# A change to a kernel

A Trainium2 kernel in raw Bass. Each change is traced through the code before it is run; then its result is given, and at the end why.

## The inputs

From the reference program:

~~~python
kernel_name = 'mk_cond_resid_d4_seqx_r4_8c9947'
~~~

The reference program's inputs, by name, type and shape:

~~~text
x: float32 [16, 256, 256]
cond_1024: float32 [16, 256]
L0_cond_position: float32 [256, 4, 2]
L0_cond_mod_w: float32 [256, 768]
L0_cond_mod_b: float32 [768]
L0_cond_w_qkv: float32 [256, 768]
L0_cond_w_out: float32 [256, 256]
L0_cond_q_norm_w: float32 [16]
L0_cond_k_norm_w: float32 [16]
L1_cond_W_f: float32 [256, 256]
L1_cond_b_f: float32 [256]
L1_cond_W_i: float32 [256, 256]
L1_cond_b_i: float32 [256]
L1_cond_W_h: float32 [256, 256]
L1_cond_b_h: float32 [256]
L2_cond_gate_w: float32 [768, 4]
L2_cond_gate_b: float32 [4]
L2_cond_time_w: float32 [256, 8]
L2_cond_time_b: float32 [8]
L2_cond_ew1: float32 [4, 256, 1024]
L2_cond_eb1: float32 [4, 1024]
L2_cond_ew2: float32 [4, 1024, 256]
L2_cond_eb2: float32 [4, 256]
L2_cond_sw1: float32 [256, 1024]
L2_cond_sb1: float32 [1024]
L2_cond_sw2: float32 [1024, 256]
L2_cond_sb2: float32 [256]
L3_cond_Wx: float32 [256, 256]
L3_cond_Wh: float32 [256, 256]
L3_cond_b: float32 [256]
~~~

## The kernel

This version passes the check below. Parts that the changes do not touch are left out, as marked.

~~~python
import concourse.bass as bass
from concourse import mybir
from collections import namedtuple
from contextlib import ExitStack
P = 128
B, T, D = 16, 256, 256
DC = D // P
TC = T // P
HEADS, HD = 16, 16
HP = HEADS // 2
SLOT = 64
NE, F = 4, 1024
# ... lines 13 to 15 left out
SMALL = [("mod_b", 6), ("b_f", 2), ("b_i", 2), ("b_h", 2), ("eb1", NE * FC), ("sb1", FC), ("eb2", NE * DC),
         ("sb2", DC), ("rnn_b", DC), ("cond", DC * B), ("qk_w", 2 * HD), ("gate_b", NE), ("time_b", 2 * NE),
# ... lines 18 to 26 left out
    def __init__(self, eng, sem, base=0):
        self.eng, self.sem, self.base, self.n, self.last = eng, sem, base, 0, None
    def op(self, ins, sem=None, value=None):
# ... lines 30 to 36 left out
    def link(self, ins, sem=None, value=None):
# ... lines 38 to 68 left out
def build(nc, x_tok, x_dm, small_in, mod_w, w_qkv, w_out, w_fih, ew1, ew2, sw1, sw2, wx, wh, out):
# ... lines 70 to 72 left out
    def sb(stack, name, shape, dt=fp32):
        return stack.enter_context(nc.sbuf_tensor(name, shape, dt))
    def ps(stack, name, shape):
        return stack.enter_context(nc.psum_tensor(name, shape, fp32))
    def sem(stack, name):
        return stack.enter_context(nc.semaphore(name))
    with hold:
# ... lines 80 to 87 left out
        def vec(name, a=None, z=None):
            at = SMALL_AT[name]
            width = dict(SMALL)[name]
            return small[:, at + (a or 0):at + (width if z is None else z)]
# ... lines 92 to 98 left out
def attention(nc, env):
    fp32, fp32r, ALU, ACT, AX = (env[k] for k in ("fp32", "fp32r", "ALU", "ACT", "AX"))
    sb, ps, sem, vec = (env[k] for k in ("sb", "ps", "sem", "vec"))
    XT, small, ident, silu, eps8 = (env[k] for k in ("XT", "small", "ident", "silu", "eps8"))
    int32 = mybir.dt.int32
    st = ExitStack()
    with st:
# ... lines 106 to 143 left out
        pA = ps(st, "pA", [P, 512])
        pR = [ps(st, f"pR{k}", [P, 2, 512]) for k in range(ROT_BANKS)]
        pO = ps(st, "pO", [P, 512])
# ... lines 147 to 216 left out
        def _(sp):
# ... lines 218 to 251 left out
        def _(pool):
# ... lines 253 to 328 left out
        def _(act):
            act.wait_ge(small_in_s, 16)
            nc.scalar.activation(sig[:].rearrange("p c b -> p (c b)"), vec("cond"), ACT.Sigmoid).then_inc(sig_ready, 1)
            nc.scalar.preload_act_table_set("natural_log_exp_and_others")
            def root(b):
# ... lines 334 to 338 left out
                nc.scalar.activation(rs[:], var[:], ACT.Ln, bias=eps6[:, 0:1], scale=1.0 / HD).then_inc(ln_ready, 1)
                act.wait_ge(ln_ready, b + 1)
                nc.scalar.activation(rs[:], rs[:], ACT.Exp, scale=-0.5).then_inc(rs_ready, 1)
            def modulate(b):
# ... lines 343 to 346 left out
                for c in range(DC):
                    i = nc.scalar.activation(hT[:, b % 3, c], pA[:, c * T:(c + 1) * T], ACT.Identity,
                                             bias=modT[:, c, bass.ds(b, 1)], scale=modT[:, DC + c, bass.ds(b, 1)])
# ... lines 350 to 517 left out
        def _(dve):
            s = Steps(dve, dve_step)
            def inverse_root(s, dst, v, tmp):
                s.link(nc.vector.tensor_scalar(dst.bitcast(int32), v.bitcast(int32), -0.5, float(0x5f3759df), ALU.mult, ALU.add))
                s.link(nc.vector.tensor_scalar(v, v, -0.5, None, ALU.mult))
                yield
                for _ in range(3):
                    s.link(nc.vector.tensor_tensor(tmp, dst, dst, ALU.mult))
                    s.link(nc.vector.tensor_tensor(tmp, tmp, v, ALU.mult))
                    yield
                    s.link(nc.vector.scalar_tensor_tensor(out=dst, in0=tmp, scalar=1.5, in1=dst, op0=ALU.add, op1=ALU.mult))
            def token_norms(a, z):
# ... lines 530 to 538 left out
                for _ in inverse_root(s, rstd[:, n0:n1], v, nmr[:, n0:n1]):
# ... lines 540 to 544 left out
            nc.vector.tensor_tensor(silu[:].rearrange("p c b -> p (c b)"), sig[:].rearrange("p c b -> p (c b)"),
                                    vec("cond"), ALU.mult).then_inc(silu_ready, 1)
# ... lines 547 to 556 left out
            s.link(nc.vector.tensor_tensor(modT[:], pR[1][:, 0, 0:3 * DC * B].rearrange("p (m b) -> p m b", b=B),
                                           vec("mod_b").unsqueeze(2).broadcast_to([P, 3 * DC, B]), ALU.add))
# ... lines 559 to 564 left out
            w2 = vec("qk_w").rearrange("p (q e) -> p q e", q=2)
            pos = vec("pos").rearrange("p (t j i) -> p t j i", t=TC, i=2)
# ... lines 567 to 707 left out
        def _(pe):
# ... lines 709 to 938 left out
def recurrence(nc, env, att):
    fp32, ALU, ACT = (env[k] for k in ("fp32", "ALU", "ACT"))
    sem, vec = (env[k] for k in ("sem", "vec"))
    XT, eps8, wfih = (env[k] for k in ("XT", "eps8", "wfih_sb"))
    st, xn, pA, pR, pO, free = (att[k] for k in ("st", "xn", "pA", "pR", "pO", "free"))
    N = 2 * T
    E = EARLY_UNITS
    room = xn[:].rearrange("p b t d -> p (b t d)")
    fg, ig, total, inv, keep, first, hid = (room[:, 2 * N * n:2 * N * (n + 1)].rearrange("p (q n) -> p q n", q=2) for n in range(7))
    after = room[:, 14 * N:14 * N + 2 * (T + 1)].rearrange("p (q n) -> p q n", q=2)
    early_zeros = room[:, 14 * N + 2 * (T + 1):14 * N + 2 * (T + 1) + T]
# ... lines 950 to 952 left out
        sem(st, n) for n in ("constant", "h_products", "in_open", "forget_open", "summed", "inverse", "in_normed", "normed", "kept",
                             "new_ready", "hid_ready"))
    i_products, f_products, log_ready, seed_ready, refined, sums_ready, after_ready, first_ready, first_added, hid_added = (
        sem(st, n) for n in ("i_products", "f_products", "log_ready", "seed_ready", "refined", "sums_ready", "after_ready",
                             "first_ready", "first_added", "hid_added"))
    h0 = vec("cond").rearrange("p (c b) -> p c b", c=DC)
# ... lines 959 to 996 left out
    def open_input(act, n):
# ... lines 998 to 1003 left out
        nc.scalar.activation(ig[:, q], bank(n, "i"), ACT.Sigmoid, bias=vec("b_i", u, u + 1)).then_inc(in_open, 1)
    def open_forget(act, n):
# ... lines 1006 to 1011 left out
        nc.scalar.activation(fg[:, q], bank(n, "f"), ACT.Sigmoid, bias=vec("b_f", u, u + 1)).then_inc(forget_open, 1)
    def logarithm(act, n):
        act.wait_ge(summed, n + 1)
        nc.scalar.activation(bank(n, "i"), total[:, n % 2], ACT.Ln, bias=eps8[:, 0:1]).then_inc(log_ready, 1)
# ... lines 1016 to 1018 left out
    def keep_of(act, n):
# ... lines 1020 to 1024 left out
        nc.scalar.activation(keep[:, q], fg[:, q], ACT.Identity, bias=eps8[:, 0:1], scale=-1.0).then_inc(kept, 1)
# ... lines 1026 to 1068 left out
    def new_info(dve, n):
# ... lines 1070 to 1074 left out
        nc.vector.scalar_tensor_tensor(out=new(n), in0=bank(n, "h"), scalar=vec("b_h", u, u + 1), in1=ig[:, q],
# ... lines 1076 to 1109 left out
CH = 16
NCH = T // CH
# ... lines 1112 to 1114 left out
FIRST = 2
def experts(nc, env):
    fp32, fp32r, ALU, ACT, AX = (env[k] for k in ("fp32", "fp32r", "ALU", "ACT", "AX"))
    sb, ps, sem, vec = (env[k] for k in ("sb", "ps", "sem", "vec"))
# ... lines 1119 to 1124 left out
    st = ExitStack()
    with st:
# ... lines 1127 to 1134 left out
        y0 = room[:, 0:DC * FIRST * T].rearrange("p (c n) -> p c n", c=DC)
# ... lines 1136 to 1147 left out
        with ExitStack() as routed:
# ... lines 1149 to 1158 left out
            earlier = sb(routed, "earlier", [P, NE, NE])
# ... lines 1160 to 1174 left out
            ph = [ps(routed, f"ph{q}", [P, 512]) for q in range(RING)]
            py = [ps(routed, f"py{q}", [P, DC, 512]) for q in range(2)]
# ... lines 1177 to 1186 left out
            def _(sp):
                sp.wait_ge(gate_mm, 1)
                for dst, src in ((wx_sb, "wx"), (wh_sb, "wh")):
# ... lines 1190 to 1197 left out
            def _(pool):
# ... lines 1199 to 1206 left out
            def _(act):
                def first_gelu(f):
# ... lines 1209 to 1211 left out
                    nc.scalar.activation(g_first[:, f % 2], ph[f % RING][:, 0:FIRST * T], ACT.Gelu_apprx_tanh,
                                         bias=vec("sb1", f, f + 1)).then_inc(gelu_first, 1)
# ... lines 1214 to 1222 left out
                nc.scalar.copy(y0, py[0][:, :, 0:FIRST * T]).then_inc(y_kept, 1)
                for t in range(TICKS):
# ... lines 1225 to 1228 left out
                    nc.scalar.activation(g[:, t % RING], ph[t % RING][:, 0:T], ACT.Gelu_apprx_tanh, bias=b1[:, n, f:f + 1]).then_inc(gelu_done, 1)
            @block.vector
            def _(dve):
# ... lines 1232 to 1243 left out
                s.op(nc.vector.tensor_tensor(prod, agg[:].rearrange("p n c b -> p (n c) b").unsqueeze(3).broadcast_to([P, 3 * DC, B, NE]),
                                             vec("gate_w").rearrange("p (k e) -> p k e", e=NE).unsqueeze(2).broadcast_to([P, 3 * DC, B, NE]),
                                             ALU.mult))
                nc.vector.tensor_tensor(prod2, silu[:].unsqueeze(3).broadcast_to([P, DC, B, 2 * NE]),
                                        vec("time_w").rearrange("p (k e) -> p k e", e=2 * NE).unsqueeze(2).broadcast_to([P, DC, B, 2 * NE]),
                                        ALU.mult).then_inc(gate_in, 1)
                dve.wait_ge(gate_mm, 1)
                s.op(nc.vector.tensor_tensor(lg[:], pgate.rearrange("p (b e) -> p b e", e=NE),
                                             vec("gate_b").unsqueeze(1).broadcast_to([P, B, NE]), ALU.add))
                s.link(nc.vector.tensor_tensor(md[:], ptime.rearrange("p (b e) -> p b e", e=2 * NE),
                                               vec("time_b").unsqueeze(1).broadcast_to([P, B, 2 * NE]), ALU.add))
# ... lines 1255 to 1278 left out
                s.op(nc.vector.tensor_tensor(
                    prod3, pairs.unsqueeze(2).broadcast_to([P, JOBS, FC, NE]),
                    vec("eb1").rearrange("p (e f) -> p f e", f=FC).unsqueeze(1).broadcast_to([P, JOBS, FC, NE]), ALU.mult))
# ... lines 1282 to 1289 left out
                def coefficients():
# ... lines 1291 to 1296 left out
                    yield
# ... lines 1298 to 1303 left out
                    yield
                    for n in range(4):
                        for k, seen in enumerate(KEPT):
# ... lines 1307 to 1309 left out
                            for c in range(DC):
                                bias = vec("eb2", e * DC + c, e * DC + c + 1)
                                if n == 0:
                                    s.op(nc.vector.tensor_scalar(bt[:, c, :, k], we[:, :, e], bias, vec("sb2", c, c + 1), ALU.mult, ALU.add))
                                else:
                                    s.op(nc.vector.scalar_tensor_tensor(out=bt[:, c, :, k], in0=we[:, :, e], scalar=bias,
                                                                        in1=bt[:, c, :, k], op0=ALU.mult, op1=ALU.add))
                        s.fence()
                        yield
# ... lines 1319 to 1357 left out
            def _(pe):
                def first_up(f):
                    if f >= RING:
                        pe.wait_ge(gelu_first, f - RING + 1)
                    for k in range(DC):
                        i = nc.tensor.matmul(ph[f % RING][:, 0:FIRST * T], raw1[:, k, f * P:(f + 1) * P], XT[:, k, :, 0:FIRST * CH],
                                             start=(k == 0), stop=(k == DC - 1))
                    i.then_inc(up_first, 1)
                def first_down(f):
                    pe.wait_ge(gelu_first, f + 1)
                    for m in range(DC):
                        i = nc.tensor.matmul(py[0][:, m, 0:FIRST * T], raw2[:, f, m * P:(m + 1) * P], g_first[:, f % 2],
                                             start=(f == 0), stop=(f == FC - 1))
                    i.then_inc(down_first, 1)
                pe.wait_ge(env["shared_in"], 32)
                for f in range(EARLY):
                    first_up(f)
                    if f >= 2:
                        first_down(f - 2)
                pe.wait_ge(gate_in, 1)
                pe.wait_ge(tables, 1)
                for k in range(3 * DC):
                    nc.tensor.matmul(pgate, ones[:], prod[:, k].rearrange("p b e -> p (b e)"), start=(k == 0), stop=(k == 3 * DC - 1))
                for k in range(DC):
                    i = nc.tensor.matmul(ptime, ones[:], prod2[:, k].rearrange("p b e -> p (b e)"), start=(k == 0), stop=(k == DC - 1))
                i.then_inc(gate_mm, 1)
                for f in range(EARLY, FC + 2):
                    if f < FC:
                        first_up(f)
                    first_down(f - 2)
                pe.wait_ge(exp_in, 1)
                def up(t):
                    n, f = t // FC, t % FC
                    if t >= RING:
                        pe.wait_ge(gelu_done, t - RING + 1)
                    if f == 0:
                        pe.wait_ge(x_split, n // TOP + 1)
                    if f % (FC // 2) == 0:
                        pe.wait_ge(w_in[0][2 * f // FC][n % 2], 16 * (n // 2 + 1))
                    dst = ph[t % RING][:, 0:T]
                    for k in range(DC):
                        whi, wlo = (w1[:, n % 2, v, k, f * P:(f + 1) * P] for v in range(2))
                        hi, lo = xhi[:, k, n // TOP], xlo[:, k, n // TOP]
                        nc.tensor.matmul(dst, whi, hi, start=(k == 0), stop=False)
                        nc.tensor.matmul(dst, whi, lo, start=False, stop=False)
                        i = nc.tensor.matmul(dst, wlo, hi, start=False, stop=(k == DC - 1))
                    i.then_inc(up_done, 1)
                def down(t):
                    n, f = t // FC, t % FC
                    pe.wait_ge(lo_done, t + 1)
                    if f % (FC // 2) == 0:
                        pe.wait_ge(w_in[1][2 * f // FC][n % 2], 16 * (n // 2 + 1))
                    if t == 0:
                        pe.wait_ge(y_kept, 1)
                    if f == 0 and n >= 2:
                        pe.wait_ge(y_added, n - 1)
                    hi, lo = ghi[:, t % RING], glo[:, t % RING]
                    for m in range(DC):
                        whi, wlo = (w2[:, n % 2, v, f, m * P:(m + 1) * P] for v in range(2))
                        dst = py[n % 2][:, m, 0:T]
                        nc.tensor.matmul(dst, whi, hi, start=(f == 0), stop=False)
                        nc.tensor.matmul(dst, whi, lo, start=False, stop=False)
                        i = nc.tensor.matmul(dst, wlo, hi, start=False, stop=(f == FC - 1))
                    i.then_inc(down_done, 1)
                for t in range(TICKS + 2):
                    if t < TICKS:
                        up(t)
                    if t >= 2:
                        down(t - 2)
        shared_and_rnn(nc, env, locals())
def shared_and_rnn(nc, env, ex):
    fp32, fp32r, ALU, ACT = (env[k] for k in ("fp32", "fp32r", "ALU", "ACT"))
    sb, ps, sem, vec = (env[k] for k in ("sb", "ps", "sem", "vec"))
    XT, out = env["XT"], env["out"]
    xhi, xlo, raw1, raw2, wx, wh = (ex[k] for k in ("xhi", "xlo", "raw1", "raw2", "wx_sb", "wh_sb"))
    N = B * CH
    QD = 4
    QW = P // QD
    RING = 3
    PAIRS = T // 2
    KEEP = 4
    st = ExitStack()
    with st:
        hs = sb(st, "hs", [P, 2, CH, DC, 2 * B])
        preT = sb(st, "preT", [P, 2, DC * 2 * B])
        xc = sb(st, "xc", [P, 2, DC, CH, B])
        staged = sb(st, "staged", [P, 2, CH, DC, B])
        row1 = sb(st, "row1", [P, 2 * B])
        g = sb(st, "gs", [P, KEEP, N])
        xf = sb(st, "xf", [P, 2, DC, B, CH])
        ph = [ps(st, f"phs{q}", [P, 512]) for q in range(RING)]
# ... lines 1449 to 1454 stand in the diff
            sem(st, n) for n in ("zeroed", "row1_set", "h_ready", "step_done", "pre_ready", "half_added", "x_ready"))
        xf_ready, up_ok, gelu_ok, down_ok = (sem(st, n) for n in ("xf_ready", "up_ok", "gelu_ok", "down_ok"))
        staged_done, out_done = ([sem(st, f"{n}{s}") for s in range(2)] for n in ("staged_done", "out_done"))
        block = st.enter_context(nc.Block())
# ... lines 1459 to 1465 stand in the diff
                    if n < FC:
                        for k in range(DC):
                            yield 2, (("up", c, n) if k == DC - 1 else None)
# ... lines 1469 to 1474 stand in the diff
            while left > 0:
                size, what = next(item, (left, None))
# ... lines 1477 to 1483 stand in the diff
            for m in range(DC):
                adds_in[ended["down", c, FC - 1] + 1 + m].append((c, m))
        def half(k):
            return slice(B * (k % 2), B * (k % 2) + B)
# ... lines 1488 to 1493 stand in the diff
                for c in range(DC):
                    for j in range(QD):
                        i = nc.tensor.matmul(dst[QW * j:QW * (j + 1)], prev[:, c], quad(wh[:, c], j), start=False, stop=(c == DC - 1), skip_group_check=True)
                i.then_inc(step_done, 1)
            def drive(p):
                c, s, at = 2 * p // CH, 2 * p // CH % 2, 2 * p % CH
                pe.wait_ge(x_ready, c + 1)
                dst = steps[p % 2].rearrange("p (k q) -> p k q", q=QW)
                pe.wait_ge(bias_set, p + 1)
                for k in range(DC):
                    for j in range(QD):
                        nc.tensor.matmul(dst[QW * j:QW * (j + 1)], xc[:, s, k, at:at + 2].rearrange("p t b -> p (t b)"), quad(wx[:, k], j),
                                         start=False, stop=False, skip_group_check=True)
            def strips(dst, weights, moving, start, stop):
                for j in range(QD):
                    i = nc.tensor.matmul(dst[QW * j:QW * (j + 1)], weights[:, QW * j:QW * (j + 1)], moving, start=start, stop=stop)
                return i
            def ffn(c):
                pe.wait_ge(xf_ready, c - FIRST + 1)
                for n in range(FC + 2):
                    if n < FC:
                        pe.wait_ge(gelu_ok, FC * (c - FIRST) + n + 1)
                        for k in range(DC):
                            i = strips(ph[n % RING][:, 0:N], raw1[:, k, n * P:(n + 1) * P], xf[:, c % 2, k], k == 0, k == DC - 1)
                            if k == DC - 1:
                                i.then_inc(up_ok, 1)
                            yield
                    if n >= 2:
                        f = n - 2
                        pe.wait_ge(gelu_ok, FC * (c - FIRST) + f + RING + 1)
                        if f == 0 and c > FIRST:
                            pe.wait_ge(x_ready, c)
                        for m in range(DC):
                            i = strips(py[:, m, 0:N], raw2[:, f, m * P:(m + 1) * P], g[:, f % KEEP], f == 0, f == FC - 1)
# ... lines 1528 to 1536 stand in the diff
            for half_pair in steps:
                dst = half_pair.rearrange("p (k q) -> p k q", q=QW)
                for j in range(QD):
                    i = nc.tensor.matmul(dst[QW * j:QW * (j + 1)], row1[:], quad(vec("rnn_b_row"), j), start=True, stop=True, skip_group_check=True)
                i.then_inc(bias_rows, 1)
# ... lines 1542 to 1548 stand in the diff
        @block.scalar
        def _(act):
            def recur(k):
                q, s, at = k // CH // 2, k // CH % 2, k % CH
                act.wait_ge(pre_ready, k + 1)
                if k % CH == 0 and k < 2 * CH:
                    act.wait_ge(zeroed, 2 + s)
                if at == 0:
                    act.wait_ge(staged_done[s], 2 * PRIMED + 2 * q)
                nc.scalar.activation(hs[:, s, at, :, half(at + 1)], preT[:, k % 2].rearrange("p (c b) -> p c b", c=DC)[:, :, half(k)],
                                     ACT.Tanh).then_inc(h_ready, 1)
            for k in range(T):
                recur(k)
                for c, f in gelus_in[k]:
                    act.wait_ge(up_ok, FC * (c - FIRST) + f + 1)
# ... lines 1564 to 1569 stand in the diff
                dve.wait_ge(zeroed, 1)
                nc.vector.tensor_copy(hs[:, 1, CH - 1, :, half(0)], vec("cond").rearrange("p (c b) -> p c b", c=DC)).then_inc(h_ready, 1)
                dve.wait_ge(bias_rows, 2)
                nc.vector.tensor_copy(bias_tile[:], steps[1]).then_inc(bias_kept, 1)
                dve.wait_ge(bias_kept, 1)
                for p in range(2):
                    nc.vector.tensor_copy(steps[p], bias_tile[:]).then_inc(bias_set, 1)
            def recur(k):
                dve.wait_ge(step_done, k + 1)
# ... lines 1579 to 1585 stand in the diff
                    if c >= FIRST:
                        dve.wait_ge(down_ok, FC * (c + 1 - FIRST) + KEEP)
                    dve.wait_ge(staged_done[s], 2 * PRIMED + 2 * (c // 2))
                y = py[:, m, 0:N].rearrange("p (b t) -> p b t", b=B)
                if c < FIRST:
                    y = ex["y0"][:, m].rearrange("p (b t) -> p b t", b=B)[:, :, CH * c:CH * (c + 1)]
                nc.vector.tensor_tensor(xc[:, s, m].rearrange("p t b -> p b t"), XT[:, m, :, CH * c:CH * (c + 1)],
                                        y, ALU.add).then_inc(half_added if m == 0 else x_ready, 1)
            for m in range(DC):
                add_x(0, m)
            bias_of_state()
            for k in range(T):
                recur(k)
                if k in (1, 3):
                    add_x(1, k // 2)
                for c, m in adds_in[k]:
                    add_x(c, m)
        @block.gpsimd
        def _(pool):
            nc.gpsimd.memset(row1[:], 0.0).then_inc(row1_set, 1)
            nc.gpsimd.memset(hs[:, 1, CH - 1], 0.0).then_inc(zeroed, 1)
            pool.wait_ge(row1_set, 1)
            nc.gpsimd.memset(row1[0:1, :], 1.0).then_inc(row1_set, 1)
            nc.gpsimd.memset(hs[:, 0], 0.0).then_inc(zeroed, 1)
            def whole_x(c):
                if c >= FIRST + 2:
                    pool.wait_ge(up_ok, FC * (c - 1 - FIRST))
                at = slice(CH * c, CH * (c + 1))
                nc.gpsimd.tensor_tensor(xf[:, c % 2], xhi[:, :, :, at].bitcast(fp32), xlo[:, :, :, at].bitcast(fp32), ALU.add).then_inc(xf_ready, 1)
            def stage(c):
                s = c % 2
                pool.wait_ge(h_ready, CH * (c + 1) + 1)
                pool.wait_ge(out_done[s], 16 * PRIMED + 16 * (c // 2))
                for e in range(2):
                    nc.gpsimd.tensor_tensor(staged[:, s, e::2], xc[:, s, :, e::2].rearrange("p c t b -> p t c b"),
                                            hs[:, s, e::2, :, half(e + 1)], ALU.add).then_inc(staged_done[s], 1)
            whole_x(FIRST)
            nc.gpsimd.memset(hs[:, 1, 0:CH - 1], 0.0).then_inc(zeroed, 1)
            whole_x(FIRST + 1)
            for c in range(NCH):
                stage(c)
                if c + FIRST + 2 < NCH:
                    whole_x(c + FIRST + 2)
        @block.sync
        def _(sp):
            for s in range(2):
                sp.sem_inc(staged_done[s], 2 * PRIMED)
                sp.sem_inc(out_done[s], 16 * PRIMED)
            sp.sem_inc(gelu_ok, RING)
            sp.sem_inc(down_ok, KEEP)
            def send(q, s):
                sp.wait_ge(staged_done[s], 2 * PRIMED + 2 * q + 2)
                sp.dma_start(out[bass.ds(2 * q + s, 1)].rearrange("o p n -> p (o n)"), staged[:, s].rearrange("p t c b -> p (t c b)"))\
                    .then_inc(out_done[s], 16)
            with sp.Fori(0, NCH // 2) as i:
                send(i, 0)
                send(i, 1)
            for s in range(2):
                sp.wait_ge(out_done[s], 16 * PRIMED + 16 * (NCH // 2))
_INS = ["x_tok", "x_dm", "small", "mod_w", "w_qkv", "w_out", "w_fih", "ew1", "ew2", "sw1", "sw2", "wx", "wh"]
def kernel(x, cond_1024, L0_cond_position, L0_cond_mod_w, L0_cond_mod_b, L0_cond_w_qkv, L0_cond_w_out,
           L0_cond_q_norm_w, L0_cond_k_norm_w, L1_cond_W_f, L1_cond_b_f, L1_cond_W_i, L1_cond_b_i, L1_cond_W_h,
           L1_cond_b_h, L2_cond_gate_w, L2_cond_gate_b, L2_cond_time_w, L2_cond_time_b, L2_cond_ew1, L2_cond_eb1,
           L2_cond_ew2, L2_cond_eb2, L2_cond_sw1, L2_cond_sb1, L2_cond_sw2, L2_cond_sb2, L3_cond_Wx, L3_cond_Wh,
           L3_cond_b):
    import numpy as np
    import concourse.bacc as bacc
    from concourse import mybir as mb
    from concourse.bass_utils import run_bass_kernel_spmd
    def columns(v):
        return np.reshape(np.asarray(v), (-1, P)).T
    def rows(w):
        w = np.asarray(w)
        return w.reshape(-1, P, w.shape[-1]).transpose(1, 0, 2).reshape(P, -1)
    def everywhere(*vs):
        v = np.concatenate([np.ravel(np.asarray(v)) for v in vs])
        return np.broadcast_to(v, (P, v.size))
    parts = {
        "mod_b": columns(L0_cond_mod_b), "b_f": columns(L1_cond_b_f), "b_i": columns(L1_cond_b_i),
        "b_h": columns(L1_cond_b_h), "eb1": columns(L2_cond_eb1), "sb1": columns(L2_cond_sb1),
        "eb2": columns(L2_cond_eb2), "sb2": columns(L2_cond_sb2), "rnn_b": columns(L3_cond_b),
# ... lines 1667 to 1671 left out
    arrays = {
        "x_tok": xs, "x_dm": xs.transpose(2, 0, 1), "small": np.concatenate([parts[n] for n, _ in SMALL], axis=1),
        "mod_w": L0_cond_mod_w, "w_qkv": L0_cond_w_qkv, "w_out": L0_cond_w_out,
        "w_fih": np.concatenate([np.asarray(w).T for w in (L1_cond_W_f, L1_cond_W_i, L1_cond_W_h)], axis=1),
        "ew1": L2_cond_ew1, "ew2": L2_cond_ew2, "sw1": L2_cond_sw1, "sw2": L2_cond_sw2, "wx": L3_cond_Wx, "wh": L3_cond_Wh,
# ... lines 1677 to 1680 left out
    out = nc.dram_tensor("out_dm", (NCH, P, DC * B * CH), mb.dt.float32, kind="ExternalOutput").ap()
    build(nc, *args, out)
    r = run_bass_kernel_spmd(nc, [{"in_" + n: a for n, a in arrays.items()}], core_ids=[0])
    o = np.asarray(r.results[0]["out_dm"]).reshape(NCH, P, CH, DC, B)
    return np.ascontiguousarray(o.transpose(4, 0, 2, 3, 1).reshape(B, T, D))
~~~

## The check

Each version is built for the chip and then run in the instruction-level simulator with its race detector on. The run must end, and the outputs must be finite and agree with the reference within bounds. A version can fail by a data race, a semaphore race, a deadlock, NaN or inf, wrong values, a read of memory that it has not written, or a refusal by the build. The simulator fills memory that was never written with NaN and refuses most reads of bytes that still belong to an earlier tile. The race detector takes semaphore waits and drains, with what follows from them, as order. Queue order serves between TensorE's matmuls and transposes, except in the row-tile case below; on another engine it does not order a compute instruction's write after an earlier compute instruction's read, whatever the distance. It also counts as data races, when nothing orders them, two engines on one PSUM bank and 32-partition quadrant, reads included; two matmuls from different row tiles of one tiling mode into one bank and quadrant; and two Pool instructions in which different Q7 cores both read or both write the same 16 partitions, the cores being counted from each operand's start partition. A wait on an engine's compute instruction covers its earlier compute instructions. Most reads of SBUF or PSUM bytes last written under another tensor's name are refused, padding included.

## Change 1, to the kernel above

~~~diff
--- before.py
+++ after.py
@@ -1449,6 +1449,9 @@
         py = ps(st, "pys", [P, DC, 512])
         pr = [ps(st, f"pr{q}", [P, 512]) for q in range(2)]
         steps = [t[:, 0:DC * QW] for t in pr]
+        drv = sb(st, "drv", [P, 2, CH // 2, DC * QW])
+        pd = ps(st, "pds", [P, DC, N])
+        drive_ok, drv_ready = sem(st, "drive_ok"), sem(st, "drv_ready")
         bias_tile = sb(st, "bias_tile", [P, DC * QW])
         bias_rows, bias_kept, bias_set = (sem(st, n) for n in ("bias_rows", "bias_kept", "bias_set"))
         zeroed, row1_set, h_ready, step_done, pre_ready, half_added, x_ready = (
@@ -1459,7 +1462,7 @@
         def quad(w, j):
             return w.rearrange("p (k q) -> p k q", q=P)[:, :, QW * j:QW * (j + 1)]
         def quota(k):
-            return 3 if k >= 4 * CH and k % 4 == 2 else 4
+            return 5 if k % 2 else 4
         def order():
             for c in range(FIRST, NCH):
                 for n in range(FC + 2):
@@ -1469,6 +1472,16 @@
                     if n >= 2:
                         for m in range(DC):
                             yield 2, (("down", c, n - 2) if m == DC - 1 else None)
+                    if n == (3 if c == FIRST else 2):
+                        for d in range(1 if c == FIRST else c - 1, c):
+                            for m in range(DC):
+                                for k in range(DC):
+                                    yield 2, (("drive", d, m) if k == DC - 1 else None)
+            for n in range(3):
+                yield 4, ("pause", n, 0)
+            for m in range(DC):
+                for k in range(DC):
+                    yield 2, (("drive", NCH - 1, m) if k == DC - 1 else None)
         counts, ended, left, item = [0] * T, {}, 0, order()
         for k in range(T):
             left += quota(k)
@@ -1477,7 +1490,10 @@
                 left -= size
                 counts[k] += 1
                 ended[what] = k
-        gelus_in, adds_in = ({k: [] for k in range(T)} for _ in range(2))
+        gelus_in, adds_in, drives_in = ({k: [] for k in range(T)} for _ in range(3))
+        for c in range(1, NCH):
+            for m in range(DC):
+                drives_in[ended["drive", c, m]].append((c, m))
         for c in range(FIRST, NCH):
             for f in range(FC):
                 gelus_in[ended["up", c, f]].append((c, f))
@@ -1488,6 +1504,8 @@
         @block.tensor
         def _(pe):
             def recur(k):
+                if k % 2 == 0 and k >= CH:
+                    pe.wait_ge(bias_set, k // 2 + 1)
                 pe.wait_ge(h_ready, k + 1)
                 prev = hs[:, (k - 1) // CH % 2, (k - 1) % CH]
                 dst = steps[k // 2 % 2].rearrange("p (k q) -> p k q", q=QW)
@@ -1528,9 +1546,25 @@
                             if m == DC - 1:
                                 i.then_inc(down_ok, 1)
                             yield
+                    if n == (3 if c == FIRST else 2):
+                        for d in range(1 if c == FIRST else c - 1, c):
+                            yield from drive_of_chunk(d)
+            def drive_of_chunk(c):
+                pe.wait_ge(x_ready, c + 1)
+                if c > 1:
+                    pe.wait_ge(drv_ready, DC * (c - 1))
+                for m in range(DC):
+                    for k in range(DC):
+                        i = strips(pd[:, m], wx[:, k, m * P:(m + 1) * P], xc[:, c % 2, k].rearrange("p t b -> p (t b)"), k == 0, k == DC - 1)
+                        if k == DC - 1:
+                            i.then_inc(drive_ok, 1)
+                        yield
             def all_ffn():
                 for c in range(FIRST, NCH):
                     yield from ffn(c)
+                for _ in range(3):
+                    yield
+                yield from drive_of_chunk(NCH - 1)
             pe.wait_ge(ex["wxh_in"], 32)
             work = all_ffn()
             pe.wait_ge(row1_set, 2)
@@ -1542,7 +1576,7 @@
             drive(0)
             for k in range(T):
                 recur(k)
-                if k % 2 == 0 and k // 2 + 1 < PAIRS:
+                if k % 2 == 0 and k + 2 < CH:
                     drive(k // 2 + 1)
                 for _ in range(counts[k]):
                     next(work, None)
@@ -1564,6 +1598,12 @@
                     act.wait_ge(down_ok, FC * (c - FIRST) + f + 1)
                     nc.scalar.activation(g[:, f % KEEP], ph[f % RING][:, 0:N], ACT.Gelu_apprx_tanh,
                                          bias=vec("sb1", f, f + 1)).then_inc(gelu_ok, 1)
+                for c, m in drives_in[k]:
+                    act.wait_ge(drive_ok, DC * (c - 1) + m + 1)
+                    if c > 2:
+                        act.wait_ge(bias_set, CH // 2 * (c - 1))
+                    nc.scalar.activation(drv[:, c % 2, :, QW * m:QW * (m + 1)], pd[:, m].rearrange("p (t b) -> p t b", b=QW),
+                                         ACT.Identity, bias=vec("rnn_b", m, m + 1)).then_inc(drv_ready, 1)
         @block.vector
         def _(dve):
             def bias_of_state():
@@ -1579,7 +1619,12 @@
                 nc.vector.transpose(preT[:, k % 2], steps[k // 2 % 2]).then_inc(pre_ready, 1)
                 if k % 2 == 1 and k // 2 + 2 < PAIRS:
                     dve.wait_ge(pre_ready, k + 1)
-                    nc.vector.tensor_copy(steps[k // 2 % 2], bias_tile[:]).then_inc(bias_set, 1)
+                    c, pair = (k + 3) // CH, (k + 3) % CH // 2
+                    if c == 0:
+                        nc.vector.tensor_copy(steps[k // 2 % 2], bias_tile[:]).then_inc(bias_set, 1)
+                    else:
+                        dve.wait_ge(drv_ready, DC * c)
+                        nc.vector.transpose(steps[k // 2 % 2], drv[:, c % 2, pair]).then_inc(bias_set, 1)
             def add_x(c, m):
                 s = c % 2
                 if m == 0:
~~~

### Trace

1. The hunks in order.
- H1 adds SBUF `drv` [P,2,8,64], PSUM `pd` [P,2,256], and semaphores `drive_ok` and `drv_ready`.
- H2 makes `quota` 4, 5, 4, 5 and so on.
- H3 adds drive items and three pauses to `order()`.
- H4 builds `drives_in`.
- H5 makes PE `recur` wait on `bias_set` for even k ≥ 16.
- H6 adds `drive_of_chunk`, which reads `wx` and `xc` and writes `pd`.
- H7 keeps the old `drive` for pairs 0 to 7 only.
- H8 has ScalarE copy `pd` to `drv` with bias `rnn_b`.
- H9 has VectorE seed `steps` by a transpose of `drv` for c ≥ 1.

2. Constants and space. DC=2, CH=16, NCH=16, N=256, QW=32, and `hs` has 2B=32 columns per c. FC is defined in left-out lines; F=1024 over P gives 8. PSUM banks: `ph` 3, `py` 2, `pr` 2, `pd` 2×256×4 = 2048 bytes, one bank. That makes 8 of 8, with the `routed` tensors released before the call. `drv` takes 2×8×64×4 = 4096 bytes per partition. The SBUF total cannot be formed from the printed lines.

3. Schedule. The cumulative quota after step k is Q(0)=4, Q(1)=9, Q(7)=36, Q(8)=40, and an item starts while `left > 0`. Chunk 2 costs 4 at n=0, 4 at n=1, 8 at n=2 and 8 at n=3, 24 so far. The drive items of chunk 1 start at offsets 24, 26 (m=0) and 28, 30 (m=1). Q(4)=22, Q(5)=27, Q(6)=31. So m=0 runs wholly in step 5 and m=1 wholly in step 6: `ended["drive",1,0]=5` and `ended["drive",1,1]=6`. Each chunk costs 64+8 = 72, which is 16 steps of quota. Chunk 3 starts at 72; its drive of chunk 2 starts at 88, 90, 92, 94. Q(18)=85, Q(19)=90, Q(20)=94, Q(21)=99, so m=0 ends at step 20 and m=1 at step 21. The last chunk ends at 1008, the pauses reach 1020, and drive 15 starts at 1020 to 1026. Q(225)=1017, Q(226)=1021, Q(227)=1026, Q(228)=1030, so it ends at steps 227 and 228. The PE generator yields once per item, pauses included, so `counts` stays aligned.

4. Is there a cycle at `pe.wait_ge(x_ready, c + 1)`? For c=1, `add_x(1, 1)` runs at k=3, before step 5. For c=2, the last down of chunk 2 starts at offset 70, in step 15 (Q(14)=67). The adds are at VectorE steps 16 and 17, and the drive starts in step 19. For c=15, the last down starts at 1006, in step 223 (Q(222)=1003, Q(223)=1008). The adds are at 224 and 225, and the drive starts at 226. VectorE needs `drv_ready ≥ 2c` first at k=16c−3, that is 13, 29 and 237, each after steps 6, 21 and 228. ScalarE's `bias_set ≥ 8(c−1)` for c=3 asks for 16. Pair 15 is seeded at k=27 and gives 16, and the ScalarE copy comes at step 36. No wait points forward.

5. Semaphore counts. `bias_set` reaches p+1 when pair p is seeded: two increments in `bias_of_state`, then one per odd k. PE's wait for k//2+1 names its own pair. `drive_ok` and `drv_ready` each have a single incrementing engine, two increments per chunk. The values `DC*(c-1)+m+1` and `DC*c` match, so no wait is ambiguous.

6. Reuse of `drv` and `pd` across chunks. Slot c%2 is rewritten for chunk c after `bias_set ≥ 8(c−1)`, which is the seed of pair 8(c−2)+7, the last reader of chunk c−2. VectorE reads after both halves are written, so every byte it reads was written under `drv`. PE's rewrite of `pd` for chunk c waits `drv_ready ≥ 2(c−1)`, which covers both ScalarE reads of chunk c−1. These close.

7. Inside one chunk, are the two halves of `pd` kept apart? `pd[:, 0]` is bytes 0 to 1023 and `pd[:, 1]` is bytes 1024 to 2047 of the same bank. `strips` writes all four quadrants, and the ScalarE copy reads all 128 partitions. The Trainium skill, "PSUM — Partial Sum Buffer", states that two engines on one bank and quadrant collide even at disjoint columns. For chunk 1:
- PE: `recur(5)`, the m=0 matmuls, `drive_ok`=1, then `recur(6)` with `pe.wait_ge(h_ready, 7)`, then `drive(4)`, then the m=1 matmuls into `pd[:, 1]`.
- ScalarE: `recur(5)`, whose Tanh brings `h_ready` to 7 (the seed gives 1, and step k gives k+2), then the read of `pd[:, 0]`, `drv_ready`=1, then `recur(6)`.

The wait on `h_ready ≥ 7` covers the Tanh of step 5 and what precedes it, not the copy that follows it. The waits in `drive(4)` are `x_ready ≥ 1` and `bias_set ≥ 5`. The seed that gives 5 is at VectorE k=5, after `step_done ≥ 6` and `pre_ready ≥ 6`, and neither follows the copy. The `drv_ready` wait in `drive_of_chunk` stands only before the m loop and is skipped for c=1. In the other direction, ScalarE waits only for `drive_ok ≥ 1`, not 2. Nothing orders the read of `pd[:, 0]` against the writes of `pd[:, 1]`. This is a bank conflict, at steps 5 and 6.

8. It recurs. For chunk 2 the read of m=0 follows the Tanh of step 20. The first m=1 matmuls start at offset 92, still in PE step 20, straight after `drive_ok`=3, with no wait between. Chunk 15 repeats the chunk 1 pattern at steps 227 and 228.

9. Accumulation in `pd`. `start` at k==0 for m=1 clears the bank's written-bits, but the m=0 group is complete by then and the data stays, so the values hold.

10. The seed transpose. It writes fp32 into PSUM from VectorE, a legal 4-byte write, with one SBUF input of shape [128,64]. Element (32j+q, 32m+s) of `drv` is feature 128m+32j+q for token s=(t,b). The 32×32 block transpose puts it at partition 32j+s, column 32m+q, which is the layout the old `drive` wrote. The `rnn_b` column m is the matching per-partition bias. The bits of `steps` stay set from the bias matmuls, so `recur` with `start=False` accumulates onto the seed. The preceding read of `steps` is ordered by `dve.wait_ge(pre_ready, k + 1)`, and PE's write of that bank by `step_done`.

11. Removed `drive` calls take their `x_ready` and `bias_set` waits with them. H5 restores `bias_set`, and `drive_of_chunk` restores `x_ready`. PE's read of `xc` slot c%2 precedes `add_x(c+2)` through that function's `down_ok` wait on later PE matmuls. The Pool `stage(c)` read of `xc` follows `h_ready`, then `pre_ready`, a VectorE instruction issued after the adds.

12. Forecast. The build fits PSUM exactly, no deadlock appears, and the layout is right. The unordered pair in step 7 exists on every schedule and is met at steps 5 and 6 of the recurrence. The version should fail with a data race on the `pd` bank.

Verdict before the run: it fails with a data race (chance of passing: 4 in 100).

### Result

The version failed with a data race.

~~~text
PsumBankConflict: PSUM bank conflict (core 0): Activation READ(pds) and the earlier PE WRITE(pds) both use PSUM bank 7, partitions 0-31, and nothing orders them: the earlier instruction is PE instruction #5909 and engine Activation is only synchronized with PE instructions through #5892.
Prior Instruction I-14726 :  PE Matmult out=[dt.float32@pds_set+256:[[512, 32], [1, 256]]] in=[dt.float32@xc_set+512:[[1024, 128], [1, 256]], dt.float32@wx_sb_set+128:[[512, 128], [1, 32]]] start_tensor_calc=True stop_tensor_calc=False tile_size=(128, 32) tile_position=(0, 0) 
Current Instruction I-19394 : ACT Activation wait:S[drive_ok]>=1 out=[dt.float32@drv_set+512:[[1024, 128], [64, 8], [1, 32]]] in=[dt.float32@pds_set:[[512, 128], [1, 256]], dt.float32@small_set+62:[[452, 128], [1, 1]], 1, 0] func=ActivationFunctionType.Identity  update:S[drv_ready]++1
~~~

## Trying a fix

Step 7 found it: the message's `drive_ok` ≥ 1 read at `pds_set` offset 0 is chunk 1's m=0 copy, and the PE write at offset 256 is m=1. No bank is spare, so the m=1 matmuls must wait for that copy.

~~~diff
--- before.py
+++ after.py
@@ -1555,4 +1555,6 @@
                     pe.wait_ge(drv_ready, DC * (c - 1))
                 for m in range(DC):
+                    if m > 0:
+                        pe.wait_ge(drv_ready, DC * (c - 1) + m)
                     for k in range(DC):
                         i = strips(pd[:, m], wx[:, k, m * P:(m + 1) * P], xc[:, c % 2, k].rearrange("p t b -> p (t b)"), k == 0, k == DC - 1)
~~~

`drv_ready` reaches 2(c-1)+1 exactly at the m=0 copy, so both orders of access close; the next chunk already waits for 2c. A cycle is the new risk. For chunk 2, PE waits within step 20, but ScalarE's copy there needs only `recur(20)`, earlier gelus and `drive_ok` ≥ 3, all issued before the wait. No gelu of that step needs a later `up`. Space is unchanged; a hidden second fault remains possible but seems unlikely. Chance of passing: 88 in 100.

The patched version passed the check.

The run confirms that one `drv_ready` wait before the m=1 matmuls removes the reported conflict and that no deadlock follows; the patched version was not run on a chip. It cures the fault. The try's "must" is too strong: the m=0 copy could instead wait for `drive_ok` ≥ 2c, so that it follows the m=1 matmuls too. It gives up the overlap of the m=1 drive matmuls with the m=0 copy: PE, recurrence steps included, now stands at that wait. Being in the shared `drive_of_chunk`, the wait serves every chunk, so no other place needs mending.

## Why change 1 failed

The rule is that two engines may not use one PSUM bank and 32-partition quadrant unordered, even at disjoint columns. The check applies it, and the Trainium skill, "PSUM — Partial Sum Buffer", states it as measured on trn2: error `PSUM_COLLISION`, with readers mostly getting wrong data. A chip would be harmed when the two overlap (not run). Before the change there was no `pd`: `drive` wrote `steps` directly, behind `bias_set`.

The trace in hindsight. Step 7 decided it. One sentence of step 8 is false: chunk 15 repeats the pattern of chunk 2, not of chunk 1. Its first m=1 matmuls start at offset 1024, below Q(227)=1026, so they run in PE step 227 straight after the last m=0 matmul. Step 2 rested on left-out lines for FC = 8 and for no other PSUM tensor being live at the call, and it left the SBUF total open. The run shows that the build fits, with `pds` in bank 7. The patched version keeps the transpose seed and the slot reuse, so steps 6, 10 and 11 hold in the simulator. The recurrences in step 8 are the same fault, not reported separately, and the same wait removes them.

To carry over. When a new PSUM tensor holds several slices in one 2 KiB bank and the PE signals per slice, check that each read of a slice is ordered against every matmul into that bank and quadrant, not only those into the slice it reads: either the reader waits for them all, or the PE waits for the read before it writes the next slice.
